# A change to a kernel

A Trainium2 kernel in raw Bass. Each change is traced through the code before it is run; then its result is given, and at the end why.

## The inputs

From the reference program:

~~~python
kernel_name = 'mk_seq_postln_d2_jaxref_r8_54e96c'
~~~

The reference program's inputs, by name, type and shape:

~~~text
L0_attn_x: float32 [2, 512, 512]
L0_attn_Wq_down: float32 [512, 64]
L0_attn_Wq_up: float32 [64, 512]
L0_attn_Wq_rope: float32 [512, 8192]
L0_attn_Wkv_down: float32 [512, 64]
L0_attn_Wk_up: float32 [64, 512]
L0_attn_Wv_up: float32 [64, 512]
L0_attn_Wk_rope: float32 [512, 64]
L0_attn_Wo: float32 [512, 512]
L0_ffn_w1: float32 [1376, 512]
L0_ffn_w3: float32 [1376, 512]
L0_ffn_w2: float32 [512, 1376]
L0_ffn_lora_A1: float32 [16, 512]
L0_ffn_lora_B1: float32 [1376, 16]
L0_ffn_lora_A3: float32 [16, 512]
L0_ffn_lora_B3: float32 [1376, 16]
L0_ffn_lora_A2: float32 [16, 1376]
L0_ffn_lora_B2: float32 [512, 16]
L1_attn_Wq: float32 [512, 4096]
L1_attn_Wk: float32 [512, 1024]
L1_attn_Wv: float32 [512, 1024]
L1_attn_Wo: float32 [4096, 512]
L1_ffn_weight: float32 [512, 512]
L1_ffn_bias: float32 [512]
L1_ffn_centroids: float32 [64, 512]
L1_ffn_assignments: int32 [512]
~~~

## The kernel

This version passes the check below. Parts that the changes do not touch are left out, as marked.

~~~python
import math
from contextlib import ExitStack
import concourse.bass as bass
from concourse import mybir
F32 = mybir.dt.float32
F32R = mybir.dt.float32r
ACT = mybir.ActivationFunctionType
ALU = mybir.AluOpType
AXX = mybir.AxisListType.X
P = 128
T = 1024
NB = 2
S = T // NB
D = 512
DC = D // P
TT = T // P
ST = S // P
# ... lines 18 to 20 left out
ROPE = 64
GH = 4
NG = NH0 // GH
PARTS = 2
CROWS = 3 * HD0
MROW = 96
KC0 = ROPE + HD0
# ... lines 28 to 32 left out
def mla_stage(nc, ctx, dram, sb, groups=NG):
    SCALE = float((HD0 + ROPE) ** -0.5)
    own = ExitStack()
    with own:
        def buf(name, shape, dt=F32):
            return own.enter_context(nc.sbuf_tensor(name, shape, dt))
        def sem(name):
            return ctx.enter_context(nc.semaphore(name))
        w_raw = buf("w_raw", [P, DC, 2, P])
        w_hi = buf("w_hi", [P, DC, 2, P], F32R)
        w_lo = buf("w_lo", [P, DC, 2, P], F32R)
        Q1 = sb["Q1"]
        Q2 = sb["Q2"]
        K1 = sb["K1"]
        K2 = sb["K2"]
        KX = sb["KX"]
        probs = buf("probs", [P, GH, ST, S])
        p_parts = buf("p_parts", [P, 2, GH, PAIRED, S], F16)
        p_hi, p_lo = p_parts[:, 0, :, :, :], p_parts[:, 1, :, :, :]
        w_up = buf("w_up", [P, 2 * D])
        v_rest = buf("v_rest", [P, PAIRED, GH, HD0])
        o_sum = buf("o_sum", [P, ST, GH, HD0])
        row_max = buf("row_max", [P, ST, GH])
        mrow = sb["mrow"]
        oT = buf("oT", [P, S])
        recip = buf("recip", [P, ST, GH, 1])
        V_slot, V_parts, V, O, ident = sb["V_slot"], sb["V_parts"], sb["V"], sb["X"], sb["ident"]
        ps_score = [own.enter_context(nc.psum_tensor(f"ps_score{i}", [P, 2, S], F32)) for i in range(2)]
        ps_max = [own.enter_context(nc.psum_tensor(f"ps_max{i}", [P, S], F32)) for i in range(2)]
        ps_x = own.enter_context(nc.psum_tensor("ps_x", [P, S], F32))
        ps_o = own.enter_context(nc.psum_tensor("ps_o", [P, S], F32))
        w_in = sem("wq_in")
        w_step = sem("wq_step")
# ... lines 66 to 73 left out
        max_taken = sem("max_taken")
        max_turned = sem("max_turned")
        row_made = sem("row_made")
        row_in = sem("row_in")
        scored = sem("scored")
        exped = sem("exped")
        p_high = sem("p_high")
        p_low = sem("p_low")
        v_step = sem("v_step")
        v_in = sem("v_in")
        pv_made = sem("pv_made")
        o_taken = sem("o_taken")
        o_turned = sem("o_turned")
        r_made = sem("r_made")
        o_made = sem("o_made")
        x_in = [sem(f"x_in{c}") for c in range(DC)]
        down_in = sem("w_down_in")
        up_in = sem("w_up_in")
        krope_in = sem("w_krope_in")
        x_split = sem("x_split")
        job_made = sem("job_made")
        job_high = sem("job_high")
# ... lines 96 to 102 stand in the diff
        parts_out = [sem(f"parts_out{m}") for m in range(DC)]
        gate_sp, gate_pool = sb["gate_sp"], sb["gate_pool"]
        jobs = [("c", 0, b) for b in range(NB)]
        jobs += [(k, m, b) for m in range(DC) for k in "qk" for b in range(NB)]
        N_R = len(jobs)
        jobs += [("r", 0, b) for b in range(NB)]
# ... lines 109 to 115 stand in the diff
        halves = probs[:, :, :, :].bitcast(F32R).rearrange("p j t s -> p (j t s)").rearrange(
            "p (r m t) -> p r m t", r=2, m=DC)
        hi = {"q": sb["X"][:, :, :].bitcast(F32R).rearrange("p t n -> p (t n)").rearrange("p (m t) -> p m t", m=DC),
              "k": halves[:, 0, :, :]}
        lo = {"q": Q1[:, :, :, :].rearrange("p b j s -> p (b j s)").rearrange("p (m t) -> p m t", m=DC),
              "k": halves[:, 1, :, :]}
        xT = p_parts[:, :, :, :, :].bitcast(F32).rearrange("p r j t s -> p (r j t s)").rearrange("p (c t) -> p c t", c=DC)
# ... lines 123 to 130 stand in the diff
            "p0 p1 T p2 v3 v2 v1 v0 m00 m01 s00 m02 q0 m03 m10 q1 q2 m11 "
            "m12 s01 m13 s10 m20 s11 m21 s20 m22 o m23 s21 m30 m31 s30 m32 s31 m33")
        ACT_ORDER = step_list(
            "w A x00 h0 t B x01 x10 "
            "x11 h1 x20 x21 h2 x30 h3 x31")
        DVE_ORDER = step_list(
            "a m00 m01 m02 m03 m10 m11 m12 m13 "
            "b m20 m21 m22 m23 m30 m31 o m32 m33")
        tiles = [at[0] for kind, at in PE_ORDER if kind == "v"]
        V_FIRST, V_LAST = tiles[0], tiles[-1]
        FIRST_PAIRED = [t for t in tiles if t < PAIRED][0]
        w_view = dram["w_qrope"].rearrange("(c p) n -> p c n", p=P)
        block = own.enter_context(nc.Block())
        def run(engine, body):
            body(0, True, groups == 1)
            if groups > 2:
                with engine.Fori(1, groups - 1) as g:
                    body(g, False, False)
            if groups > 1:
                body(groups - 1, False, True)
        @block.sync
        def _(sp):
            def load_w(g):
                sp.dma_start(w_raw[:, :, :, :].rearrange("p c a n -> p c (a n)"),
                             w_view[:, :, bass.ds(g * 2 * P, 2 * P)]).then_inc(w_in, 16)
            def rows(tile, src, g, b, row, parts, landed):
                at = ROPE + row * HD0
                sp.dma_start(tile[at:at + parts * HD0, b, :, :].bitcast(F32),
                             dram[src][bass.ds(g * GH, GH), 0:parts * HD0, b * S:(b + 1) * S].rearrange("h r t -> r h t"))\
                  .then_inc(landed, 16)
            def max_keys(g, b):
                rows(KX, "content_k", g, b, 0, 1, max_in[b])
            def content(g, b):
                rows(Q2, "content_q", g, b, 0, 1, max_in[b])
                rows(Q2, "content_q", g, b, 1, 2, content_in[b])
                rows(K2, "content_k", g, b, 0, 2, content_in[b])
                rows(K2, "content_k", g, b, 2, 1, content_in[b])
            def copy_q(n, b):
                sp.wait_ge(q_high, 2 * n + 2)
                sp.dma_start(Q1[0:ROPE, b, :, :].bitcast(F32), Q2[0:ROPE, b, :, :].bitcast(F32)).then_inc(q_copied[b], 16)
            sp.dma_start(w_down, dram["w_down"].rearrange("(c p) n -> p c n", p=P)).then_inc(down_in, 16)
            for c in range(DC):
                sp.dma_start(xT[:, c, :], dram["xT"][c * P:(c + 1) * P, :]).then_inc(x_in[c], 16)
            sp.dma_start(w_up[0:LAT, 0:D], dram["w_qup"]).then_inc(up_in, 16)
            sp.dma_start(w_up[LAT:P, :], dram["w_kvup"]).then_inc(up_in, 16)
            sp.dma_start(w_krope, dram["w_krope"].rearrange("(c p) n -> p c n", p=P)).then_inc(krope_in, 16)
            load_w(0)
            def store(m):
                for i, k in enumerate("qk"):
                    n = NB + 2 * NB * m + NB * i + NB - 1
                    sp.wait_ge(job_high, n + 1)
                    sp.wait_ge(job_low, n + 1 - NB)
                    for r, part in enumerate((hi[k], lo[k])):
# ... lines 184 to 198 stand in the diff
                sp.wait_ge(parts_out[m], 64)
            def body(g, first, last):
                for b in range(NB):
                    n = 2 * g + b
                    sp.wait_ge(row_made, n + 1)
                    sp.dma_start(Q2[MROW:MROW + 1, b, :, :].bitcast(F32), mrow[0:GH, :].bitcast(F32)).then_inc(row_in, 16)
                    if not last:
                        max_keys(g + 1, b)
                    if b == 0 and not last:
                        sp.wait_ge(w_split, 2 * g + 2)
                        sp.sem_inc(gate_sp, 1)
                        load_w(g + 1)
                    if not (last and b == 1):
                        copy_q(n + 1, 1 - b)
                    if not last:
                        sp.wait_ge(scored, 8 * (n + 1))
                        sp.sem_inc(gate_sp, 1)
                        content(g + 1, b)
            run(sp, body)
        @block.gpsimd
        def _(pool):
            def split_w(g, pair):
                if pair == 0:
                    pool.wait_ge(w_in, 16 * (g + 1))
                pool.wait_ge(w_split, 2 * g + pair)
                pool.wait_ge(q_made, 4 * g - 1 + pair)
                pool.sem_inc(gate_pool, 1)
                pool.tensor_copy(w_hi[:, :, pair, :], w_raw[:, :, pair, :]).then_inc(w_step, 1)
                pool.wait_ge(w_step, 2 * g + pair + 1)
                pool.tensor_tensor(w_lo[:, :, pair, :], w_raw[:, :, pair, :], w_hi[:, :, pair, :],
                                   ALU.subtract).then_inc(w_split, 1)
            def values(g, b, n, first):
                if not first:
                    pool.wait_ge(pv_made, n - 1)
                    pool.sem_inc(gate_pool, 1)
                def heads(t, count):
                    return V[:, b * ST + t:b * ST + t + count, bass.ds(g * GH * HD0, GH * HD0)].rearrange(
                        "p t (h d) -> p t h d", h=GH)
# ... lines 237 to 247 left out
                pool.sem_inc(gate_pool, 1)
                pool.tensor_tensor(v_rest[:, :, :, :], v_rest[:, :, :, :], part(V_parts, 1), ALU.subtract).then_inc(v_step, 1)
                pool.wait_ge(v_step, 4 * n + 4)
                pool.sem_inc(gate_pool, 1)
                pool.tensor_copy(part(V_parts, 2), v_rest[:, :, :, :]).then_inc(v_in, 1)
            def low_p(n, j):
                pool.wait_ge(p_high, GH * n + j + 1)
                pool.sem_inc(gate_pool, 1)
                pool.tensor_tensor(p_lo[:, j, :, :], probs[:, j, 0:PAIRED, :], p_hi[:, j, :, :], ALU.subtract)\
                    .then_inc(p_low, 1)
            def body(g, first, last):
                for b in range(NB):
                    n = 2 * g + b
                    if b == 0 and not last:
                        split_w(g + 1, 0)
                    if first and b == 0:
                        pool.wait_ge(job_high, len(jobs))
                        pool.sem_inc(gate_pool, 1)
                    low_p(n, 0)
                    if b == 0 and not last:
                        split_w(g + 1, 1)
# ... lines 269 to 297 stand in the diff
                                   ALU.subtract).then_inc(w_split, 1)
            for b in range(NB):
                pool.wait_ge(rope_low, b + 1)
                pool.tensor_copy(K2[0:ROPE, b, 1:GH, :], K2[0:ROPE, b, 0:1, :].broadcast_to([ROPE, GH - 1, S]))\
                    .then_inc(rope_spread, 1)
            run(pool, body)
        @block.scalar
        def _(act):
            def high(n, b, pair, src=ps_x):
                act.wait_ge(q_made, 2 * n + pair + 1)
                for k in range(2):
                    ins = act.activation(Q2[0:ROPE, b, 2 * pair + k, :], src[k * ROPE:(k + 1) * ROPE, :], ACT.Copy)
                ins.then_inc(q_high, 1)
            def exp(n, j, half):
                act.wait_ge(scored, 8 * n + 2 * j + half + 1)
                act.activation(probs[:, j, 2 * half:2 * half + 2, :], ps_score[half][:, :, :], ACT.Exp,
                               scale=SCALE).then_inc(exped, 1)
            def high_p(n, j):
                act.wait_ge(exped, 8 * n + 2 * j + 1)
                act.activation(p_hi[:, j, :, :], probs[:, j, 0:PAIRED, :], ACT.Copy).then_inc(p_high, 1)
# ... lines 318 to 326 stand in the diff
                if kind == "c":
                    out = cT[:, b * S:(b + 1) * S]
                elif kind == "r":
                    out = K1[:, b, :]
                elif kind == "v":
                    out = V[:, m, :]
                else:
                    out = hi[kind][:, m, b * S:(b + 1) * S]
                act.activation(out, bank(n), ACT.Copy).then_inc(job_high, 1)
                if kind == "r":
# ... lines 337 to 353 stand in the diff
                for b in range(NB):
                    n = 2 * g + b
                    more = not (last and b == 1)
                    before = not (first and b == 0)
# ... lines 358 to 363 stand in the diff
                                act.wait_ge(row_in, 16 * n)
                            act.activation(mrow[0:GH, :], ps_max[0][0:GH, :], ACT.Copy, scale=-1.0,
                                           bias=EXP_SHIFT / SCALE).then_inc(row_made, 1)
                        if kind == "t" and before:
                            take_o(n - 1)
                        if kind == "x":
                            exp(n, at[0], at[1])
                        if kind == "h":
                            high_p(n, at[0])
                        if kind == "B" and more:
                            high(n + 1, 1 - b, 1)
            run(act, body)
            take_o(2 * groups - 1)
        @block.vector
        def _(dve):
            def low(n, b, pair, src=ps_x):
                dve.wait_ge(q_high, 2 * n + pair + 1)
                for k in range(2):
                    ins = dve.tensor_tensor(Q1[ROPE:P, b, 2 * pair + k, :], src[k * ROPE:(k + 1) * ROPE, :],
                                            Q2[0:ROPE, b, 2 * pair + k, :], ALU.subtract)
                ins.then_inc(q_low, 1)
            def take_max(n, j, t):
                dve.wait_ge(max_made, 16 * n + 4 * j + t + 1)
                dve.tensor_reduce(row_max[:, t, j:j + 1], ps_max[t % 2][:, :], axis=AXX, op=ALU.max)\
                   .then_inc(max_taken, 1)
            def normalise(g, b, n):
                dve.wait_ge(o_turned, n + 1)
                outs = ps_x[:, :].rearrange("p (u m) -> p u m", u=ST * GH)
                dve.reciprocal(recip[:, :, :, :].rearrange("p t h a -> p (t h) a"), outs[:, :, VP * HD0:VP * HD0 + 1])\
                   .then_inc(r_made, 1)
                dve.tensor_reduce(o_sum[:, :, :, :].rearrange("p t h d -> p (t h) d"),
                                  outs[:, :, 0:VP * HD0].rearrange("p u (d k) -> p u d k", k=VP), axis=AXX, op=ALU.add)\
                   .then_inc(r_made, 1)
                dve.wait_ge(r_made, 2 * n + 2)
                dve.tensor_tensor(O[:, b * ST:(b + 1) * ST, bass.ds(g * GH * HD0, GH * HD0)].rearrange(
                    "p t (h d) -> p t h d", h=GH), o_sum[:, :, :, :],
                    recip[:, :, :, :].broadcast_to([P, ST, GH, HD0]), ALU.mult).then_inc(o_made, 1)
            def rope_keys(b):
                n = N_R + b
# ... lines 403 to 412 stand in the diff
                dve.wait_ge(x_split, 2 * c + 1)
                dve.tensor_tensor(sb["xl"][:, c, :], xT[:, c, :], sb["xh"][:, c, :], ALU.subtract).then_inc(x_split, 1)
            for n in range(NB, N_R):
                kind, m, b = jobs[n]
                dve.wait_ge(job_high, n + 1)
                dve.tensor_tensor(lo[kind][:, m, b * S:(b + 1) * S], bank(n), hi[kind][:, m, b * S:(b + 1) * S],
                                  ALU.subtract).then_inc(job_low, 1)
            rope_keys(0)
            for pair in range(2):
                dve.wait_ge(parts_out[pair], 64)
                low(0, 0, pair, (ps_x, ps_o)[pair])
# ... lines 424 to 431 stand in the diff
                for b in range(NB):
                    n = 2 * g + b
                    more = not (last and b == 1)
                    for kind, at in DVE_ORDER:
                        if kind == "a" and more:
                            low(n + 1, 1 - b, 0)
                        if kind == "m" and more:
                            take_max(n + 1, at[0], at[1])
                        if kind == "b" and more:
                            low(n + 1, 1 - b, 1)
                        if kind == "o" and not (first and b == 0):
                            normalise(g - 1 + b, 1 - b, n - 1)
            run(dve, body)
            normalise(groups - 1, 1, 2 * groups - 1)
            dve.wait_ge(o_made, 2 * groups)
        @block.tensor
        def _(pe):
            def queries(g, b, pair, third, out=ps_x):
                if b == 0 and third == 0:
                    pe.wait_ge(w_split, 2 * g + pair + 1)
                w, x = ((w_hi, "xh"), (w_lo, "xh"), (w_hi, "xl"))[third]
                for c in range(DC):
                    last = pe.matmul(out[:, :], w[:, c, pair, :], sb[x][:, c, b * S:(b + 1) * S],
                                     start=third == c == 0, stop=third == 2 and c == DC - 1)
                if third == 2:
                    last.then_inc(q_made, 1)
            def max_scores(g, b, n, j, t, wait_free=True):
# ... lines 459 to 466 left out
                pe.matmul(ps_max[t % 2][:, :], Q2[0:KC0, b, j, t * P:(t + 1) * P], KX[0:KC0, b, j, :],
                          start=True, stop=True).then_inc(max_made, 1)
            def scores(g, n, b, j, half, wait_free=True):
# ... lines 470 to 476 left out
                for k in range(2):
# ... lines 478 to 480 left out
                    last = pe.matmul(ps_score[half][:, k, :], K2[0:MROW + 1, b, j, t * P:(t + 1) * P],
                                     Q2[0:MROW + 1, b, j, :], start=False, stop=True)
                last.then_inc(scored, 1)
            def outputs(n, b, t):
                if t == V_FIRST:
                    pe.wait_ge(exped, 8 * (n + 1))
                    pe.wait_ge(v_in, 2 * n + 2)
                if t >= PAIRED:
                    for j in range(GH):
                        pe.matmul(ps_o[32 * j:32 * (j + 1), :], V_slot[:, b, t - PAIRED, j, :], probs[:, j, t, :],
                                  start=t == V_FIRST, stop=False)
                    return
                if t == FIRST_PAIRED:
                    pe.wait_ge(p_low, GH * (n + 1))
                for part in (p_hi, p_lo):
                    for j in range(GH):
                        last = pe.matmul(ps_o[32 * j:32 * (j + 1), :], V_parts[:, b, t, j, :], part[:, j, t, :],
                                         start=False, stop=t == V_LAST and part is p_lo)
                if t == V_LAST:
                    last.then_inc(pv_made, 1)
            def turn_o(n):
                pe.wait_ge(o_taken, n + 1)
# ... lines 503 to 524 stand in the diff
                                     start=True, stop=True)
                elif kind == "k":
                    last = pe.matmul(out, w_up[LAT:P, m * P:(m + 1) * P], cT[LAT:P, b * S:(b + 1) * S],
                                     start=True, stop=True)
                else:
                    last = pe.matmul(out, cT[LAT:P, m * P:(m + 1) * P], w_up[LAT:P, D:2 * D],
                                     start=True, stop=True)
                last.then_inc(job_made, 1)
            pe.wait_ge(down_in, 16)
            for c in range(DC):
                pe.wait_ge(x_in[c], 16)
                for b in range(NB):
                    last = pe.matmul(bank(b), w_down[:, c, :], xT[:, c, b * S:(b + 1) * S],
                                     start=c == 0, stop=c == DC - 1)
                    if c == DC - 1:
                        last.then_inc(job_made, 1)
            pe.wait_ge(up_in, 32)
            pe.wait_ge(job_high, NB)
            for n in range(NB, N_R):
                job(n)
            job(N_R)
            pe.wait_ge(x_split, 2 * DC)
            for pair in range(2):
                pe.wait_ge(job_high, N_R - 4 + pair + 1)
                pe.wait_ge(job_low, N_R - 4 + pair + 1 - NB)
                for third in range(3):
                    queries(0, 0, pair, third, (ps_x, ps_o)[pair])
# ... lines 552 to 578 stand in the diff
                                else:
                                    pe.wait_ge(o_made, n - 1)
                            queries(g + b, 1 - b, 0, at[0])
                        if kind == "T":
                            pe.wait_ge(max_taken, 16 * (n + 1))
                            for t in range(ST):
                                ins = pe.transpose(ps_max[0][0:GH, t * P:(t + 1) * P], row_max[:, t, :], ident[:, :])
                            ins.then_inc(max_turned, 1)
                        if kind == "v" and before:
# ... lines 588 to 597 stand in the diff
                            if more:
                                pe.wait_ge(q_low, 2 * n + 4)
                            else:
                                pe.wait_ge(o_made, n - 1)
                            turn_o(n - 1)
                        if kind == "q" and more:
                            if at[0] == 0:
                                pe.wait_ge(q_low, 2 * n + 3)
                            queries(g + b, 1 - b, 1, at[0])
            run(pe, body)
            for t in tiles:
                outputs(2 * groups - 1, 1, t)
            pe.wait_ge(o_made, 2 * groups - 1)
            turn_o(2 * groups - 1)
EPS = 1e-5
HID = 1376
HT = 11
HP = HT * P
RANK = 16
LORA_SCALE = 2.0
NKV = 8
GQ = 4
# ... lines 620 to 622 left out
def merge_heads_stage(nc, ctx, dram, sb, ffn):
    own = ExitStack()
    with own:
        def sem(name):
            return ctx.enter_context(nc.semaphore(name))
        X, ident = sb["X"], sb["ident"]
        x = own.enter_context(nc.sbuf_tensor("x_sb", [P, TT, D], F32))
        wo = own.enter_context(nc.sbuf_tensor("wo0_sb", [P, DC, D], F32))
        oT = own.enter_context(nc.sbuf_tensor("oT0", [P, 2, DC, P], F32))
# ... lines 632 to 654 left out
        def _(pe):
# ... lines 656 to 663 left out
            for t in range(TT):
                if t + 1 < TT:
# ... lines 666 to 669 left out
                for c in range(DC):
                    last = pe.matmul(made[t % 2][:, :], oT[:, t % 2, c, :], wo[:, c, :], start=c == 0, stop=c == DC - 1)
                last.then_inc(y_made, 1)
        @block.scalar
        def _(act):
            for t in range(TT):
# ... lines 676 to 678 left out
                act.activation(oT[:, t % 2, :, :], turned[t % 2][:, :, :], ACT.Copy).then_inc(o_taken, 1)
# ... lines 680 to 685 left out
        def _(dve):
            for t in range(TT):
# ... lines 688 to 695 left out
            dve.wait_ge(counted, TT)
            dve.wait_ge(ffn["lora_low"], 5)
def norm_stage(nc, ctx, name, sb, round, out=None, ahead=None):
    own = ExitStack()
    with own:
        X, ident = sb["X"], sb["ident"]
        stats = sb["stats"]
        moments = own.enter_context(nc.sbuf_tensor(name + "moments", [P, TT, 2], F32))
        dev = own.enter_context(nc.sbuf_tensor(name + "dev", [P, TT], F32))
# ... lines 705 to 707 left out
        if not round:
            for s in ("eps_set", "mean_var", "rooted", "inverse", "normed", "x_turned", "high", "low"):
                sb["norm_" + s] = ctx.enter_context(nc.semaphore("norm_" + s))
# ... lines 711 to 714 left out
        base = round * TT
        block = own.enter_context(nc.Block())
        @block.vector
        def _(dve):
            dve.memset(eps[:, :], EPS).then_inc(eps_set, 1)
            for t in range(TT):
# ... lines 721 to 724 left out
            for t in range(TT):
                dve.tensor_scalar(X[:, t, :], X[:, t, :], moments[:, t, 0:1], dev[:, t:t + 1],
                                  ALU.subtract, ALU.mult).then_inc(normed, 1)
            if out is None:
                for t in range(TT):
# ... lines 730 to 732 left out
                dve.wait_ge(low, base + TT)
        @block.scalar
        def _(act):
            act.wait_ge(eps_set, round + 1)
            act.activation(unused[:, :], eps[:, :], ACT.Sqrt)
            act.wait_ge(mean_var, base + TT)
            act.activation(dev[:, :], moments[:, :, 1], ACT.Sqrt, bias=eps[:, 0:1]).then_inc(rooted, 1)
            if out is None:
                for t in range(TT):
                    act.wait_ge(x_turned, base + t + 1)
                    act.activation(sb["xh"][:, :, t * P:(t + 1) * P], turned[t % 4][:, :, :], ACT.Copy)\
                       .then_inc(high, 1)
        @block.tensor
        def _(pe):
            if out is None:
                for t in range(TT):
# ... lines 749 to 755 left out
        def _(sp):
            if ahead is not None:
                ahead(sp)
            if out is not None:
                rows = out.rearrange("(t p) n -> p t n", p=P)
                for t in range(TT):
                    sp.wait_ge(normed, base + t + 1)
                    sp.dma_start(rows[:, t, :], X[:, t, :]).then_inc(stored, 16)
                sp.wait_ge(stored, 16 * TT)
# ... lines 765 to 769 left out
def swiglu_memory(nc, own, ctx):
# ... lines 771 to 773 left out
    def sem(name):
        m[name] = ctx.enter_context(nc.semaphore("ffn_" + name))
    buf("raw", [P, RAW, W13 + D])
    buf("w_hi", [P, RING, 2, DC, P], F32R)
# ... lines 778 to 800 left out
def swiglu_lora_high(act, m):
    act.wait_ge(m["lora_in"], 64)
    act.activation(m["a_hi"][:, :, :], m["a_raw"][:, :, :], ACT.Copy).then_inc(m["lora_high"], 1)
    act.activation(m["b2"][:, :], m["b2_raw"][:, :], ACT.Copy).then_inc(m["lora_high"], 1)
    act.activation(m["a2"][:, :], m["a2_raw"][:, :], ACT.Copy).then_inc(m["lora_high"], 1)
    for i in range(2):
        act.activation(m["b"][:, i, :], m["b_raw"][:, i, :], ACT.Copy).then_inc(m["lora_high"], 1)
def swiglu_lora_low(dve, m, part):
# ... lines 809 to 812 left out
    elif part == 1:
        out, raw, high = m["b2"][rows[1], :], m["b2_raw"][rows[1], :], m["b2"][rows[1], :]
    elif part == 2:
# ... lines 816 to 820 left out
def swiglu_w_high(act, m, s):
    act.wait_ge(m["raw_in"][s % RAW], 16 * (s // RAW + 1))
    act.activation(m["w_hi"][:, s % RING, :, :, :].rearrange("p i c n -> p (i c n)"), m["raw"][:, s % RAW, 0:W13],
                   ACT.Copy).then_inc(m["w_high"], 1)
def swiglu_w_low(pool, m, s):
    pool.wait_ge(m["w_high"], s + 1)
    pool.tensor_tensor(m["w_lo"][:, s % RING, :, :, :].rearrange("p i c n -> p (i c n)"), m["raw"][:, s % RAW, 0:W13],
                       m["w_hi"][:, s % RING, :, :, :].rearrange("p i c n -> p (i c n)"), ALU.subtract)\
        .then_inc(m["w_low"], 1)
AHEAD = 2
def swiglu_stage(nc, ctx, dram, sb, mem):
    own = ExitStack()
    with own:
        def buf(name, shape, dt=F32):
            return own.enter_context(nc.sbuf_tensor("ffn_" + name, shape, dt))
        def sem(name):
            return ctx.enter_context(nc.semaphore("ffn_" + name))
        X, xh, xl = sb["X"], sb["xh"], sb["xl"]
        w_hi, w_lo, raw = mem["w_hi"], mem["w_lo"], mem["raw"]
# ... lines 840 to 883 left out
        def _(act):
            for s, (half, m) in enumerate(STEPS):
                if m == 0:
                    act.wait_ge(u_made, half + 1)
                    act.activation(u[:, :], ps_u[0:SLOTS, :], ACT.Copy, scale=LORA_SCALE).then_inc(u_high, 1)
# ... lines 889 to 891 left out
                act.activation(w2_hi[:, s % RING, :], raw[:, s % RAW, W13:W13 + D], ACT.Copy).then_inc(w2_high, 1)
# ... lines 893 to 903 left out
                act.activation(g_hi[:, s % 2, :], g[:, s % 2, :], ACT.Copy).then_inc(g_high, 1)
        @block.vector
        def _(dve):
# ... lines 907 to 944 left out
            dve.wait_ge(counted, TT)
        @block.tensor
        def _(pe):
# ... lines 948 to 964 left out
            def project(s, half, m):
                pe.wait_ge(w_low, s + 1)
                w = (w_hi, w_lo)
# ... lines 968 to 1023 left out
def gqa_stage(nc, ctx, dram, sb, mem):
    own = ExitStack()
    with own:
        def buf(name, shape, dt=F32):
            return own.enter_context(nc.sbuf_tensor(name, shape, dt))
        def psum(name, shape):
            return own.enter_context(nc.psum_tensor(name, shape, F32))
        def sem(name):
            return ctx.enter_context(nc.semaphore("gqa_" + name))
# ... lines 1033 to 1040 left out
        V = buf("v1", [P, NB, ST, P])
# ... lines 1042 to 1045 left out
        O = [buf(f"o_{k}", [P, NB, GQ, S], F32R) for k in ("hi", "lo")]
# ... lines 1047 to 1085 left out
        first_splits = [([w[:, i] for w in parts], raw[:, i], count)
                        for i in range(2) for parts, raw, count in ((wkv, wkv_raw, wkv_split), (wq, wq_raw, wq_split))]
# ... lines 1088 to 1116 left out
        def _(pool):
# ... lines 1118 to 1125 left out
            def split(parts, raw, count, at_step):
                pool.sem_inc(gate_pool, 1)
                hi, lo = parts
# ... lines 1129 to 1138 left out
            def rope(n, at, parts):
                pool.wait_ge(summed, n + 1)
                pool.sem_inc(gate_pool, 1)
                pool.tensor_copy(parts[0], roped[:, at, :]).then_inc(r_high, 1)
                pool.wait_ge(r_high, n + 1)
                pool.tensor_tensor(parts[1], roped[:, at, :], parts[0], ALU.subtract).then_inc(r_low, 1)
# ... lines 1145 to 1154 left out
            def body(kv, last):
# ... lines 1156 to 1159 left out
                for u in range(2, NU):
# ... lines 1161 to 1168 left out
                    kind, h = after[u]
                    if kind == "o" or not last:
                        n += 1
                        {"o": split_o, "kv": split_kv, "q": split_q}[kind](h, s + n)
# ... lines 1173 to 1183 left out
        def _(act):
            def values(kv, b):
                act.wait_ge(made, START + PER * kv + b + 1)
                act.activation(probsT[:, b, :], ps_r[(START + b) % 2][:, :], ACT.Copy).then_inc(v_taken, 1)
            def turned_values(kv, b):
                act.wait_ge(v_turned, NB * kv + b + 1)
                act.activation(V[:, b, :, :], ps_t[b][:, :].rearrange("p (t n) -> p t n", t=ST), ACT.Copy)\
# ... lines 1191 to 1198 left out
            def take_turned(kv, u, k):
                act.wait_ge(turned, 3 * (NU * kv + u) + k + 1)
                n = S if k < 2 else 2 * P
                act.activation(probsT[:, k, 0:n], ps_t[(u + k) % 2][:, 0:n], ACT.Copy).then_inc(t_taken, 1)
            def take_outputs(kv, u):
                i = NU * kv + u
                act.wait_ge(pv_made, i + 1)
                act.activation(O[0][:, u % 2, u // 2, :], ps_o[:, :], ACT.Copy).then_inc(o_high, 1)
            act.sem_inc(exped, ONE)
            act.wait_ge(wqkv_in, 32)
            for parts, raw, _ in first_splits:
                act.activation(parts[0], raw, ACT.Copy).then_inc(step, 1)
# ... lines 1211 to 1228 left out
        def _(dve):
            def rope(n, ring, bank, keys, take, at, first=False, second=False):
                dve.wait_ge(made, ring + 1)
                if not first:
                    dve.wait_ge(summed, n)
                if not first and not second:
# ... lines 1235 to 1270 left out
            def body(kv, last):
# ... lines 1272 to 1299 left out
                for j in range(2, TT):
                    add_out(j)
            run(dve, body)
            dve.wait_ge(counted, TT)
        @block.tensor
        def _(pe):
# ... lines 1306 to 1343 left out
            def outputs(i, u):
                b = u % 2
                pe.wait_ge(o_low, ONE + i)
                for k, piece in enumerate(pieces):
                    pe.wait_ge(t_taken, 3 * i + k + 1)
                    for tile, at in piece:
                        last = pe.matmul(ps_o[:, tile * P:S], V[:, b, tile, :], probsT[:, k, at:at + S - tile * P],
# ... lines 1351 to 1372 left out
            def body(kv, last):
# ... lines 1374 to 1391 left out
                for u in range(1, NU):
# ... lines 1393 to 1399 left out
                    elif not last:
# ... lines 1401 to 1419 left out
                for j in range(ST, TT):
                    merge(last, tk, j)
            run(pe, body)
def cluster_memory(nc, own, ctx):
# ... lines 1424 to 1427 left out
    for name in ("cent_in", "w_in", "small_in"):
        m[name] = ctx.enter_context(nc.semaphore("cl_" + name))
    return m
def cluster_loads(sp, dram, m):
    sp.dma_start(m["cent"][:, :, :], dram["centroids"].rearrange("(c p) n -> p c n", p=P)).then_inc(m["cent_in"], 16)
    sp.dma_start(m["w_dense"][:, :, :], dram["w_dense"].rearrange("(c p) n -> p c n", p=P)).then_inc(m["w_in"], 16)
    sp.dma_start(m["assign_i"][:, :], dram["assignments"].partition_broadcast(NCL)).then_inc(m["small_in"], 16)
    sp.dma_start(m["bias_sb"][:, :], dram["bias"].rearrange("(a n) -> a n", a=1)).then_inc(m["small_in"], 16)
def cluster_stage(nc, ctx, sb, mem):
    own = ExitStack()
    with own:
        def buf(name, shape, dt=F32):
            return own.enter_context(nc.sbuf_tensor(name, shape, dt))
        def sem(name):
            return ctx.enter_context(nc.semaphore("cl_" + name))
# ... lines 1443 to 1448 left out
        ones = buf("ones_sb", [P, P])
# ... lines 1450 to 1457 left out
        soft = buf("soft", [P, TT, NCL])
        top = buf("top", [P, TT, 1])
        total = buf("total", [P, TT, 1])
        query = buf("query", [P, TT])
# ... lines 1462 to 1464 left out
        ps_l = own.enter_context(nc.psum_tensor("ps_l", [P, TT, NCL], F32))
# ... lines 1466 to 1468 left out
        cent_in, w_in, small_in = mem["cent_in"], mem["w_in"], mem["small_in"]
# ... lines 1470 to 1490 left out
        def _(pool):
            pool.memset(ones[:, :], 1.0).then_inc(ones_set, 1)
# ... lines 1493 to 1495 left out
        def _(act):
            act.wait_ge(w_in, 16)
            act.activation(wh[:, :, :], w[:, :, :], ACT.Copy).then_inc(w_done, 1)
            for b in range(NB):
                act.wait_ge(turnable, b + 1)
                act.activation(logits_T[:, b, :], (ps_c, ps_h)[b][0:NCL, :], ACT.Copy).then_inc(turn_taken, 1)
# ... lines 1502 to 1504 left out
        def _(dve):
# ... lines 1506 to 1520 left out
            dve.tensor_copy(ones_r[:, :], ones[0:1, :]).then_inc(bias_done, 1)
            dve.wait_ge(logits, 1)
            after(dve.tensor_reduce(top[:, :, 0], ps_l[:, :, :], axis=AXX, op=ALU.max))
            dve.tensor_tensor(soft[:, :, :], ps_l[:, :, :], top[:, :, :].broadcast_to([P, TT, NCL]),
# ... lines 1525 to 1528 left out
            after(dve.tensor_tensor(soft[:, :, :], soft[:, :, :], total[:, :, :].broadcast_to([P, TT, NCL]), ALU.mult))
# ... lines 1530 to 1540 left out
            for t in range(TT):
# ... lines 1542 to 1548 left out
            dve.wait_ge(stats_made, TT)
        @block.tensor
        def _(pe):
# ... lines 1552 to 1585 left out
            pe.matmul(ps_c[0:NCL, 0:1], any_hit[:, :], ones[:, 0:1], start=True, stop=True).then_inc(counted, 1)
            dense_tile(2)
            pe.wait_ge(onehot_done, 1)
            pe.matmul(ps_h[:, :], ones[0:NCL, :], onehot[:, :], start=True, stop=True).then_inc(column_made, 1)
            for t in range(3, TT):
                dense_tile(t)
def program(nc, dram, out):
    for name in ("content_q", "content_k"):
        dram[name] = nc.dram_tensor(name, (NH0, PARTS * HD0, T), F32, kind="Internal").ap()
    with ExitStack() as ctx:
        def keep(stack, name, shape, dt=F32):
            sb[name] = stack.enter_context(nc.sbuf_tensor(name, shape, dt))
        sb = {name: ctx.enter_context(nc.semaphore(name)) for name in ("gate_sp", "gate_pool")}
        keep(ctx, "ident", [P, P])
        keep(ctx, "X", [P, TT, D])
        keep(ctx, "xh", [P, DC, T], F32R)
        keep(ctx, "xl", [P, DC, T], F32R)
        keep(ctx, "stats", [P, TT, 6])
        with ExitStack() as layer:
            for name in ("Q1", "Q2", "K2", "KX"):
                keep(layer, name, [P, NB, GH, S], F32R)
            keep(layer, "K1", [P, NB, S], F32R)
            keep(layer, "V", [P, TT, D])
            keep(layer, "V_slot", [P, NB, ST - PAIRED, GH, 32])
            keep(layer, "V_parts", [P, NB, PAIRED, GH, 32], BF16)
            keep(layer, "mrow", [GH, S], F32R)
# ... lines 1612 to 1626 left out
def layouts(i):
# ... lines 1628 to 1640 left out
    x = i["L0_attn_x"].reshape(T, D)
    w13 = pad(np.stack([i["L0_ffn_w1"].T, i["L0_ffn_w3"].T]), 2)
# ... lines 1643 to 1647 left out
    return {
        "x": x,
        "xT": x.T,
# ... lines 1651 to 1656 left out
        "w_ffn": np.concatenate([w13.reshape(2, DC, P, HT, P).transpose(3, 2, 0, 1, 4).reshape(HT, P, W13),
                                 pad(i["L0_ffn_w2"].T, 0).reshape(HT, P, D)], 2),
        "lora_a13": np.tile(np.concatenate([i["L0_ffn_lora_A1"], i["L0_ffn_lora_A3"]], 0).T, (1, 3)),
        "lora_b13": np.tile(np.stack([np.pad(i["L0_ffn_lora_B1"].T, ((0, RANK), (0, HP - HID))),
                                      np.pad(i["L0_ffn_lora_B3"].T, ((RANK, 0), (0, HP - HID)))]), (1, 3, 1)),
        "lora_a2": slots(pad(i["L0_ffn_lora_A2"], 1), 0),
        "lora_b2": slots(i["L0_ffn_lora_B2"].T, 0),
# ... lines 1664 to 1667 left out
        "w_dense": i["L1_ffn_weight"].T,
        "bias": i["L1_ffn_bias"],
        "centroids": i["L1_ffn_centroids"].T,
        "assignments": i["L1_ffn_assignments"],
    }
def kernel(**inputs):
# ... lines 1674 to 1678 left out
    dram = {n[3:]: nc.dram_tensor(n, a.shape, mybir.dt.from_np(a.dtype), kind="ExternalInput").ap()
            for n, a in arrays.items()}
    out = nc.dram_tensor("out", (T, D), F32, kind="ExternalOutput").ap()
# ... lines 1682 to 1684 left out
~~~

## The check

Each version is built for the chip and then run in the instruction-level simulator with its race detector on. The run must end, and the outputs must be finite and agree with the reference within bounds. A version can fail by a data race, a semaphore race, a deadlock, NaN or inf, wrong values, a read of memory that it has not written, or a refusal by the build. The simulator fills memory that was never written with NaN and refuses most reads of bytes that still belong to an earlier tile.

## Change 1, to the kernel above

~~~diff
--- before.py
+++ after.py
@@ -96,7 +96,6 @@
         job_low = sem("job_low")
         set_up = sem("set_up")
         zeros_set = sem("zeros_set")
-        rows_set = sem("rows_set")
         rope_set = sem("rope_set")
         rope_low = sem("rope_low")
         rope_spread = sem("rope_spread")
@@ -109,7 +108,7 @@
         N_V = len(jobs)
         jobs += [("v", t, 0) for t in range(TT)]
         def bank(n):
-            k = n % 8 if n < N_R else n % 4
+            k = n % 8 if n < N_R else n - N_R + 2 if n < N_V else (n - N_V) % 3
             if k < 4:
                 return ps_score[k // 2][:, k % 2, :]
             return (ps_max[0], ps_max[1], ps_x, ps_o)[k - 4][:, :]
@@ -123,8 +122,6 @@
         cT = V[:, 6:8, :].rearrange("p t n -> p (t n)")
         w_down = V[:, 5, :].rearrange("p (c n) -> p c n", c=DC)
         w_krope = V[:, 4, :].rearrange("p (c n) -> p c n", c=DC)
-        ones = V[:, 3, :]
-        zeros = oT
         def step_list(text):
             return [(step[0], [int(c) for c in step[1:]]) for step in text.split()]
         PE_ORDER = step_list(
@@ -184,15 +181,13 @@
                         heads = dram["content_" + k][m * 32:(m + 1) * 32, r * HD0:(r + 1) * HD0, :]
                         sp.dma_start(heads, part[:, m, :].bitcast(F32)).then_inc(parts_out[m], 16)
             store(0)
-            store(1)
             sp.wait_ge(parts_out[0], 64)
-            sp.wait_ge(zeros_set, 2)
-            sp.wait_ge(rows_set, 4)
+            sp.wait_ge(zeros_set, 4)
             for b in range(NB):
                 max_keys(0, b)
                 content(0, b)
-            store(2)
-            store(3)
+            for m in range(1, DC):
+                store(m)
             sp.wait_ge(parts_out[1], 64)
             copy_q(0, 0)
             for m in range(2, DC):
@@ -269,29 +264,16 @@
                     values(g, b, n, first)
                     for j in range(1, GH):
                         low_p(n, j)
-            pool.memset(zeros[:, :], 0.0).then_inc(set_up, 1)
-            pool.wait_ge(set_up, 1)
-            pool.memset(ones[MROW:MROW + 1, :], 1.0).then_inc(set_up, 1)
-            pool.wait_ge(set_up, 2)
             for slot in (V_slot, V_parts):
                 pool.memset(slot[:, :, :, :, :], 0.0).then_inc(set_up, 1)
-            pool.wait_ge(set_up, 4)
+            pool.wait_ge(set_up, 2)
             for slot in (V_slot, V_parts):
                 pool.memset(slot[:, :, :, :, VP * HD0:VP * HD0 + 1], 1.0).then_inc(set_up, 1)
             pool.memset(ident[:, :], 0.0).then_inc(set_up, 1)
-            pool.wait_ge(set_up, 7)
+            pool.wait_ge(set_up, 5)
             pool.affine_select(out=ident[:, :], in_=ident[:, :], compare_op=ALU.not_equal, fill=1.0,
                                base=0, pattern=[[-1, P]], channel_multiplier=1).then_inc(set_up, 1)
-            pool.wait_ge(set_up, 8)
-            for tile in (Q2, K2):
-                pool.tensor_copy(tile[ROPE:P, 1, :, :], zeros[ROPE:P, :].rearrange("p (a s) -> p a s", a=1)
-                                 .broadcast_to([ROPE, GH, S])).then_inc(rows_set, 1)
-            pool.wait_ge(rows_set, 2)
-            pool.wait_ge(zeros_set, 2)
-            for b in range(NB):
-                pool.tensor_copy(K2[MROW:MROW + 1, b, :, :], ones[MROW:MROW + 1, :].rearrange("p (a s) -> p a s", a=1)
-                                 .broadcast_to([1, GH, S])).then_inc(rows_set, 1)
-            pool.wait_ge(rows_set, 4)
+            pool.wait_ge(set_up, 6)
             for pair in range(2):
                 pool.wait_ge(w_step, pair + 1)
                 pool.tensor_tensor(w_lo[:, :, pair, :], w_raw[:, :, pair, :], w_hi[:, :, pair, :],
@@ -318,9 +300,6 @@
             def take_o(n):
                 act.wait_ge(pv_made, n + 1)
                 act.activation(oT[:, :], ps_o[:, :], ACT.Copy).then_inc(o_taken, 1)
-            act.wait_ge(w_in, 16)
-            for pair in range(2):
-                act.activation(w_hi[:, :, pair, :], w_raw[:, :, pair, :], ACT.Copy).then_inc(w_step, 1)
             def job(n):
                 kind, m, b = jobs[n]
                 act.wait_ge(job_made, n + 1)
@@ -337,17 +316,17 @@
                     act.wait_ge(job_high, n + 1)
                     for j in range(GH):
                         act.activation(KX[0:ROPE, b, j, :], K1[0:ROPE, b, :], ACT.Copy).then_inc(rope_set, 1)
-            for n in range(N_R):
+            for n in range(N_R // 2):
                 job(n)
-            job(N_R)
+            act.wait_ge(w_in, 16)
+            for pair in range(2):
+                act.activation(w_hi[:, :, pair, :], w_raw[:, :, pair, :], ACT.Copy).then_inc(w_step, 1)
+            for n in range(N_R // 2, N_R + 1):
+                job(n)
             high(0, 0, 0)
             high(0, 0, 1, ps_o)
             job(N_R + 1)
-            for n in range(N_V, N_V + 6):
-                job(n)
-            act.wait_ge(job_made, len(jobs))
-            for n in range(N_V + 6, len(jobs)):
-                job(n)
+            job(N_V)
             for m in range(DC):
                 act.wait_ge(parts_out[m], 64)
             def body(g, first, last):
@@ -358,6 +337,11 @@
                     for kind, at in ACT_ORDER:
                         if kind == "A" and more:
                             high(n + 1, 1 - b, 0)
+                        if kind == "A" and not before:
+                            for t in range(1, TT):
+                                if t == 6:
+                                    act.wait_ge(job_made, len(jobs))
+                                job(N_V + t)
                         if kind == "w":
                             act.wait_ge(max_turned, n + 1)
                             if before:
@@ -403,10 +387,12 @@
                 dve.wait_ge(job_high, n + 1)
                 dve.tensor_tensor(K2[0:ROPE, b, 0, :], bank(n)[0:ROPE, :], K1[0:ROPE, b, :], ALU.subtract)\
                    .then_inc(rope_low, 1)
-            dve.wait_ge(set_up, 1)
-            for tile in (Q2, K2):
-                dve.tensor_copy(tile[ROPE:P, 0, :, :], zeros[ROPE:P, :].rearrange("p (a s) -> p a s", a=1)
-                                .broadcast_to([ROPE, GH, S])).then_inc(zeros_set, 1)
+            for b in range(NB):
+                for tile in (Q2, K2):
+                    dve.memset(tile[ROPE:P, b, :, :].bitcast(F32), 0.0).then_inc(zeros_set, 1)
+            dve.wait_ge(zeros_set, 2 * NB)
+            for b in range(NB):
+                dve.memset(K2[MROW:MROW + 1, b, :, :].bitcast(F32), 1.0).then_inc(zeros_set, 1)
             for c in range(DC):
                 dve.wait_ge(x_in[c], 16)
                 dve.tensor_copy(sb["xh"][:, c, :], xT[:, c, :]).then_inc(x_split, 1)
@@ -424,8 +410,7 @@
                 for j in range(2 * pair, 2 * pair + 2):
                     for t in range(ST):
                         take_max(0, j, t)
-                if pair == 0:
-                    rope_keys(1)
+            rope_keys(1)
             for m in range(2, DC):
                 dve.wait_ge(parts_out[m], 64)
             def body(g, first, last):
@@ -503,22 +488,22 @@
                 for t in range(ST):
                     last = pe.transpose(ps_x[:, t * P:(t + 1) * P], oT[:, t * P:(t + 1) * P], ident[:, :])
                 last.then_inc(o_turned, 1)
-            def job(n, parts=(0, 1)):
+            def job(n, chunks=range(DC)):
                 kind, m, b = jobs[n]
-                if parts[0] == 0 and n >= 8:
-                    before = n - 8 if n < N_V else n - 4
+                if chunks[0] == 0 and n >= 8:
+                    before = n - 8 if n < N_V else N_R - 2 + n - N_V if n < N_V + 3 else n - 3
                     pe.wait_ge(job_high, before + 1)
                     if NB <= before < N_R:
                         pe.wait_ge(job_low, before + 1 - NB)
-                    elif N_R <= before < N_V:
-                        pe.wait_ge(rope_low, before - N_R + 1)
+                    elif before == N_R:
+                        pe.wait_ge(rope_low, 1)
                 out = bank(n)
                 if kind == "r":
-                    if parts[0] == 0:
+                    if chunks[0] == 0:
                         pe.wait_ge(krope_in, 16)
-                    for c in range(2 * parts[0], 2 * parts[-1] + 2):
+                    for c in chunks:
                         last = pe.matmul(out, w_krope[:, c, :], xT[:, c, b * S:(b + 1) * S], start=c == 0, stop=c == DC - 1)
-                    if parts[-1] == 0:
+                    if chunks[-1] != DC - 1:
                         return
                 elif kind == "q":
                     last = pe.matmul(out, w_up[0:LAT, m * P:(m + 1) * P], cT[0:LAT, b * S:(b + 1) * S],
@@ -552,27 +537,23 @@
             pe.wait_ge(rope_set, GH)
             def first_max(k):
                 max_scores(0, 0, 0, k // 4, k % 4, wait_free=k >= 2)
-            first_max(0)
-            first_max(1)
-            job(N_R + 1, (0,))
-            first_max(2)
-            first_max(3)
-            job(N_R + 1, (1,))
-            first_max(4)
-            first_max(5)
-            for t in range(TT):
-                if t < 5:
-                    first_max(6 + 2 * t)
-                    first_max(7 + 2 * t)
-                job(N_V + t)
-            pe.wait_ge(set_up, 8)
+            for pair in range(2 * GH):
+                first_max(2 * pair)
+                first_max(2 * pair + 1)
+                if pair < DC:
+                    job(N_R + 1, (pair,))
+                elif pair < DC + 3:
+                    queries(0, 1, 0, pair - DC)
+                else:
+                    job(N_V)
+            pe.wait_ge(set_up, 6)
             def body(g, first, last):
                 for b in range(NB):
                     n = 2 * g + b
                     more = not (last and b == 1)
                     before = not (first and b == 0)
                     for kind, at in PE_ORDER:
-                        if kind == "p" and more:
+                        if kind == "p" and more and before:
                             if at[0] == 0:
                                 if first:
                                     pe.wait_ge(q_low, 2 * n + 2)
@@ -588,10 +569,15 @@
                             outputs(n - 1, 1 - b, at[0])
                         if kind == "s":
                             scores(g, n, b, at[0], at[1], wait_free=before or at[0] > 0)
-                        if first and b == 0 and (kind, at) == ("m", [0, 0]):
+                        if kind == "T" and not before:
+                            for v in range(1, TT):
+                                job(N_V + v)
+                            pe.wait_ge(rope_set, NB * GH)
+                        if kind == "s" and not before and at == [0, 0]:
                             pe.wait_ge(job_high, len(jobs))
-                            pe.wait_ge(rope_set, NB * GH)
-                            pe.wait_ge(rope_spread, NB)
+                            pe.wait_ge(rope_low, NB)
+                        if kind == "s" and first and at == [0, 0]:
+                            pe.wait_ge(rope_spread, b + 1)
                         if kind == "m" and more:
                             max_scores(g + b, 1 - b, n + 1, at[0], at[1])
                         if kind == "o" and before:
~~~

### Trace

Step 1. Hunks in order.
- `rows_set` is removed.
- `bank(n)` is remapped for the r and v jobs.
- `ones` and `zeros = oT` go.
- SP keeps only `store(0)` before the first content loads, and its wait becomes `zeros_set, 4`. Stores 1 to 3 follow.
- Pool loses its zero, one and row copies, and the `set_up` counts shrink to 2, 5 and 6.
- ACT splits w after nine jobs. It runs only `job(N_V)` before the body and the other seven v jobs at step "A" of n=0.
- DVE memsets Q2, K2 and the row of ones itself. `rope_keys(1)` moves behind all first maxima.
- PE `job` takes chunks and a new `before`. The first maxima interleave job 19, `queries(0, 1, 0, .)` and job 20. Step p is skipped at n=0, v jobs 21 to 27 run at T, and the waits before scores move.

Step 2. Job numbers: c is 0,1; q/k are 2..17, so N_R=18; r is 18,19, so N_V=20; v is 20..27, length 28. New banks: 18→2, 19→3, 20→0, 21→1, 22→2, 23→0, 24→1, 25→2, 26→0, 27→1. Does `before` name the last user each time?
- 18→10 (10%8=2) and 19→11 (bank 3).
- 20→16 (bank 0), 21→17 (bank 1) and 22→18 (bank 2).
- 23→20, 24→21, up to 27→24.

All match. For 16 and 17 the `job_low` wait is 15 and 16. For 22, `before == N_R` adds `rope_low, 1`, which covers the DVE read of bank 2. Job 19 in bank 3 has no later job. Its DVE reader must end before scores, and `pe.wait_ge(rope_low, NB)` at the first s00 does that.

Step 3. Chunks. `job(18)` uses `range(DC)`. `job(19, (pair,))` for pair 0..3 starts at c=0, stops at c=3, and returns without an increment unless `chunks[-1] == 3`. The matmuls between go to ps_max, so another group's `start` does not clear bank 3's bits.

Step 4. Zero rows. DVE issues four memsets over partitions 64..127 of Q2 and K2 (`zeros_set` 1..4), waits for 4, then sets K2 row 96 for both b (5, 6). SP waits for 4 before content. Can content DMAs collide with the unfinished row of ones? HD0 follows from the store: 32 heads by HD0 rows fill 128 partitions, so HD0=4 and content occupies rows 64..75. Row 96 is apart. The `mrow` DMA writes Q2 row 96, which is already zeroed at count 4.

Step 5. Does anything wait for counts 5 and 6 before scores read `K2[0:MROW + 1, ...]`? No direct wait exists. PE waits for `x_split, 2 * DC`, whose increments come from later DVE instructions, and the Trainium skill says VectorE's queue is strict FIFO. `high` likewise relies on its second instruction's increment to cover the first. The order holds through `x_split`.

Step 6. Is the memset legal? `tile[ROPE:P, b].bitcast(F32)` is a 4-byte SBUF output starting at partition 64; row 96 is also a quadrant start. An fp32r matmul later reads bytes that an F32 instruction wrote. The values 0 and 1 are exact. Whether the builder wants a rounding producer is not stated by the Trainium skill; the DMAs into these tiles use the same bitcast, but they are DMAs. This remains a risk that no printed line settles.

Step 7. Pool counts. Two memsets give 2, two ones columns 4, ident 5 and affine_select 6. The waits of 2, 5 and 6, and PE's `set_up, 6` before the first transpose, agree. oT is now first written by `take_o`, before `turn_o` reads it. V[:, 3] no longer holds ones, so V job 3 meets nothing there.

Step 8. w split. ACT does jobs 0..8, waits `w_in, 16`, splits, then does 9..18. `load_w(0)` is issued by SP before any store, so nothing circular arises. Pool's `w_step` waits follow.

Step 9. `queries(0, 1, 0, third)` at pairs 4, 5, 6 writes ps_x with no printed wait; the old p0 waited for `q_low, 2`. Who still reads ps_x? `high(0,0,0)` and `low(0,0,0)` do. DVE runs that `low` before any `take_max`, and `low` waits for `q_high, 1`. `first_max(8)` and `first_max(9)` come first with `wait_free=True`. The body of that wait is left out (lines 459 to 466), but ps_max has two banks and DVE's `max_taken` is what frees them. A maximum taken implies `low(0,0,0)` ended. ps_o, which holds pair 1, is not touched. `q_made` becomes 3, which ACT's `high(1, 1, 0)` waits for.

Step 10. Start-up progress. SP: store(0), content, store(1), and so on. DVE's `parts_out[1]` wait before `low(0,0,1)` is met by store(1), whose waits are on `job_high` and `job_low` only. PE's first_max(6) and (7) need only maxima of heads 0 and 1, so job 19 finishes; ACT then runs `high(0,0,1)`, job 19, job 20. DVE reaches `rope_keys(1)` after max 16. Pool's `rope_low, 2` follows. No cycle appears.

Step 11. The v jobs. PE at T of n=0 waits `max_taken, 16`, transposes (increment `max_turned`), then runs jobs 21..27. ACT: w waits `max_turned, 1`, A takes high, then t=1..7. PE job 24 needs `job_high` 22 (t=1) and job 27 needs 25 (t=4). ACT stops only at t=6 for `job_made, 28`, having already done t=5. Both advance.

Step 12. Overlays. Writing V[:, 4] (w_krope) waits for `job_made` 25, after job 19. V[:, 6:8] (cT) is written only after `job_made` 28. p_hi over xT is written after scores, hence after job 19. probs over the k parts and Q1 b=1 over q parts m=2,3 are guarded by ACT's and DVE's `parts_out` waits. Pool reads V after `job_high, len(jobs)`.

Step 13. KX b=1: `rope_set, 8` is now awaited at the end of T, before m00 of n=1. `rope_spread, b + 1` precedes s00 at b=0 and b=1 of the first group, and each scores call reads only K2[..., b]. s00 also waits `job_high, 28`, which frees banks 0 to 2.

Step 14. Skipped p at n=0: `queries(0,1,0)` was already issued whole, and q0 waits `q_low, 3`, so pair 1 overwrites ps_x only after pair 0 is read. For n=1, p0 waits `q_low, 4`. Pool's `split_w(1, 0)` waits `q_made, 3`, the last use of pair 0 in group 0.

Step 15. No fault was found. The riskiest access is the early write of ps_x, closed by DVE order behind `max_taken`; next comes the F32 memset of F32R tiles. The forecast is a pass, with leftover risk in the unseen waits of `max_scores` and in a builder check.

Verdict before the run: it passes the check (chance of passing: 80 in 100).

### Result

The version failed with a data race.

~~~text
PsumBankConflict: PSUM bank conflict (core 0): Activation READ(ps_score0) and the earlier PE WRITE(ps_score0) both use PSUM bank 0, partitions 0-31, and nothing orders them: the earlier instruction is PE instruction #100 and engine Activation is only synchronized with PE instructions through #96.
Prior Instruction I-1474 :  PE Matmult out=[dt.float32@ps_score0_set:[[1024, 128], [1, 512]]] in=[dt.float32r@Q2_set:[[4096, 97], [1, 512]], dt.float32r@K2_set:[[4096, 97], [1, 128]]] start_tensor_calc=False stop_tensor_calc=True tile_size=(128, 128) tile_position=(0, 0) 
Current Instruction I-581 : ACT Activation wait:S[job_made]>=27 out=[dt.float32@V_set+3072:[[4096, 128], [1, 512]]] in=[dt.float32@ps_score0_set:[[1024, 128], [1, 512]], 0, 1, 0] func=ActivationFunctionType.Copy  update:S[job_high]++1
~~~

## Trying a fix

ACT's `job(26)`, seen in `job_made` >= 27, reads bank 0 of `ps_score0`. The earlier PE write is the 97-row matmul of `scores`; ACT is synchronized only through PE instruction #96, the write being near #100. `bank(26)` is (26 - 20) % 3 = 0. The change put `pe.wait_ge(job_high, len(jobs))` under a test for `s` that follows the `s` branch calling `scores`. In step s00 PE therefore writes the bank first and waits afterwards; formerly the wait stood at m00, ahead of s00. The `rope_low` and `rope_spread` waits share the slip, leaving bank 3 and the K2 copies unguarded too. A repair must put all three before that call; later branches cannot protect it. The T branch's `rope_set` wait already precedes m00.

~~~diff
--- before.py
+++ after.py
@@ -568,4 +568,9 @@
                         if kind == "v" and before:
                             outputs(n - 1, 1 - b, at[0])
+                        if kind == "s" and not before and at == [0, 0]:
+                            pe.wait_ge(job_high, len(jobs))
+                            pe.wait_ge(rope_low, NB)
+                        if kind == "s" and first and at == [0, 0]:
+                            pe.wait_ge(rope_spread, b + 1)
                         if kind == "s":
                             scores(g, n, b, at[0], at[1], wait_free=before or at[0] > 0)
@@ -574,9 +579,4 @@
                                 job(N_V + v)
                             pe.wait_ge(rope_set, NB * GH)
-                        if kind == "s" and not before and at == [0, 0]:
-                            pe.wait_ge(job_high, len(jobs))
-                            pe.wait_ge(rope_low, NB)
-                        if kind == "s" and first and at == [0, 0]:
-                            pe.wait_ge(rope_spread, b + 1)
                         if kind == "m" and more:
                             max_scores(g + b, 1 - b, n + 1, at[0], at[1])
~~~

PE now waits for `job_high` 28, `rope_low` 2 and `rope_spread` 1 before its first score write, and for `rope_spread` 2 before s00 of n=1. ACT runs all v jobs at A, before its first `exp`, and PE has issued them at T, so no cycle appears. DVE reaches `rope_keys(1)` after the first maxima, already issued. The remaining risk is a second fault in a later overlay or in a left-out wait; it weighs modestly. Chance of passing: 88 in 100.

The patched version passed the check.

The message and the run bear out that the misplaced `job_high` wait was the fault; the patched version was not run on a chip. The patch cures it and keeps the change. "leaving bank 3 and the K2 copies unguarded too" is false: s00 writes banks 0 and 1 and reads head 0, and both waits preceded s01 and s10. So "must put all three" is too strong: by the printed lines moving `job_high` suffices, and the other two moves only order s00 more. That smaller patch was not run, and lines 478 to 480 of `scores` are left out. "ACT runs all v jobs at A" is false for job 20: ACT runs it before the body, and PE issues it right after the first maxima, before T. The argument against a cycle still holds.

## Why change 1 failed

A wait holds back only the instructions issued after it on its engine. Before the change `job_high` was awaited at m00, and "m00 m01" precede "s00" in `PE_ORDER`. The Trainium skill's PSUM page says that a TensorE write overlapping a ScalarE read of one bank and quadrant raises `PSUM_COLLISION` and spoils reads. A score written before the copy would also replace value tile 6.

The trace in hindsight. Step 13 went wrong: "s00 also waits `job_high, 28`, which frees banks 0 to 2", and "`rope_spread, b + 1` precedes s00". It took `if kind == "s"` beside a wait to mean a wait before the scores, without placing the `scores(...)` call. The diff's last hunk prints that call as context above the added waits. Walking one "s" entry through the chain of ifs would have shown matmuls first and waits second. Step 2 had already listed the late v jobs in banks 0 and 1.

The closing claim of step 2, that `rope_low, NB` guards bank 3 "at the first s00", assumes the same order. It does no harm to bank 3, since s00 writes only `ps_score[0]` and the wait still precedes s01.

Step 5 rests on the order of DVE's queue: the increment of a later DVE instruction stands for the memsets of the row of ones. The patched version keeps that path, and its pass settles it for the simulator only.

To carry over. When waits are moved onto another step of a chain of `if kind == ...` branches, check that each is emitted above the first call whose instructions it must hold back, which may be that step's own call. Do this especially when a new bank map lets late setup jobs share that call's PSUM banks.
